# A change to a kernel

A Trainium2 kernel in raw Bass. Each change is traced through the code before it is run; then its result is given, and at the end why.

## The inputs

From the reference program:

~~~python
kernel_name = 'mk_adj_resnorm_d1_adj_r2_fb7ef5'
~~~

The reference program's inputs, by name, type and shape:

~~~text
x: float32 [128, 128, 384]
adj: float32 [128, 128, 128]
L0_gnn_Wl: float32 [2, 384, 384]
L0_gnn_bl: float32 [2, 384]
L0_gnn_Ws: float32 [2, 384, 384]
L0_gnn_bs: float32 [2, 384]
L0_gnn_Wr: float32 [2, 384, 384]
L0_gnn_br: float32 [2, 384]
L0_gnn_ln_w: float32 [2, 384]
L0_gnn_ln_b: float32 [2, 384]
~~~

## The kernel

This version passes the check below. Parts that the changes do not touch are left out, as marked.

~~~python
from contextlib import ExitStack
import concourse.bass as bass
from concourse import mybir
F32 = mybir.dt.float32
F32R = mybir.dt.float32r
ALU = mybir.AluOpType
ACT = mybir.ActivationFunctionType
AX = mybir.AxisListType
P = 128
B = 32
UP, LOW, SELF = range(3)
HI, LO = range(2)
TERMS = [(HI, HI), (LO, HI), (HI, LO)]
NEGMAX, EXPSUM, ADJSUM, DENOM, DIAG, COLS = range(6)
ATTN_EPS = 1e-10
GNN_EPS = 1e-12
OUT_EPS = 1e-5
MOST = 3.4e38
def graph_block(nc: bass.Bass, xT: bass.AP, x: bass.AP, adj: bass.AP, WT: bass.AP, bias: bass.AP,
                gain_cols: bass.AP, shift_cols: bass.AP, gain_row: bass.AP, shift_row: bass.AP, out: bass.AP):
    G, N, D = x.shape
    C = D // P
    assert N == P and D == C * P and G % 4 == 0 and G >= 16
    SCALE = float(D) ** -0.5
    FIRST, LAST = 8, G - 4
    UNROLL = 4
    END = G + 5
    with ExitStack() as ctx:
        def sb(name, shape, dtype=F32):
            return ctx.enter_context(nc.sbuf_tensor(name, shape, dtype))
# ... lines 31 to 34 left out
        w_raw = sb("w_raw", [P, 2, 3, C, D])
        w = sb("w", [P, 2, 3, 2, C, D], F32R)
        bias_all = sb("bias_all", [P, 2, 3, D])
        gain1 = sb("gain1", [P, C])
        shift1 = sb("shift1", [P, C])
        gain2 = sb("gain2", [P, D])
        shift2 = sb("shift2", [P, D])
        ident = sb("ident", [P, P])
        ident_r = sb("ident_r", [P, P], F32R)
        sides = sb("sides", [P, 2, P])
        neg_half = sb("neg_half", [P, 1])
        xt_raw = sb("xt_raw", [P, 2, C, N])
        xn = sb("xn", [P, 2, D])
        adj_tile = [sb("adj_layer1", [P, 2, N]), sb("adj_layer2", [P, 2, N])]
        hT = [sb("hT_layer1", [P, 2, 2, C, N], F32R), sb("hT_layer2", [P, 2, 2, C, N], F32R)]
        cross = [sb(f"cross{k}", [P, N], F32R) for k in (1, 2)]
        U = [sb(f"scores{k}", [P, N]) for k in (1, 2)]
        A = [sb(f"attn{k}", [P, N]) for k in (1, 2)]
        diag_scratch = [sb(f"diag_scratch{k}", [P, N]) for k in (1, 2)]
        AT = [sb(f"attnT{k}", [P, 2, N]) for k in (1, 2)]
        AT_split = [sb(f"attnT_split{k}", [P, 2, 2, N], F32R) for k in (1, 2)]
        A_blocks = sb("attn_blocks", [P, 2, 2, N])
        AT_whole = sb("attnT_whole", [P, 2, N])
        rows_blocks = sb("rows_blocks", [P, D])
        rowsT = sb("rowsT", [P, C, N])
        proj = [sb(f"proj{k}", [P, 3, D]) for k in (1, 2)]
        proj_split = [sb(f"proj_split{k}", [P, 2, 2, D], F32R) for k in (1, 2)]
# ... lines 62 to 72 stand in the diff
        o = sb("o", [P, 2, D])
        p_proj = bank("p_proj", [P, 3, 512])
        p_gather = [bank("p_gather1", [P, 512]), bank("p_gather2", [P, 512])]
        p_score = [bank("p_score1", [P, 4, N]), bank("p_score2", [P, 4, N])]
        E = [p_score[0][:, 2, :], p_score[1][:, 2, :]]
        p_rows = bank("p_rows", [P, 4, N])
        p_attnT = p_rows[:, 3, :]
# ... lines 80 to 86 stand in the diff
        s_const = sem("s_const")
        s_xt = [sem("s_xt_even"), sem("s_xt_odd")]
        s_xn = [sem("s_xn_even"), sem("s_xn_odd")]
        s_adj = [[sem("s_adj1_even"), sem("s_adj1_odd")], [sem("s_adj2_even"), sem("s_adj2_odd")]]
        s_out = [sem("s_out_even"), sem("s_out_odd")]
        s_attn_out = [sem("s_attn_out_even"), sem("s_attn_out_odd")]
        s_attn_in = [sem("s_attn_in_even"), sem("s_attn_in_odd")]
        s_rows_out = [sem("s_rows_out_even"), sem("s_rows_out_odd")]
        s_rows_in = [sem("s_rows_in_even"), sem("s_rows_in_odd")]
# ... lines 96 to 103 left out
        s_lo = per_layer("s_lo")
        s_parts = per_layer("s_parts")
        s_score = per_layer("s_score")
        s_cross = per_layer("s_cross")
        s_negmax = per_layer("s_negmax")
        s_exp = per_layer("s_exp")
        s_attn = per_layer("s_attn")
        s_diag = per_layer("s_diag")
        s_denom2 = per_layer("s_denom2")
        s_attn_blocks = per_layer("s_attn_blocks")
        s_attnT = sem("s_attnT")
        s_side = per_layer("s_side")
        s_side_hi = per_layer("s_side_hi")
        s_side_lo = per_layer("s_side_lo")
# ... lines 118 to 122 left out
        s_proj_lo = per_layer("s_proj_lo")
        s_gather = per_layer("s_gather")
        s_whole = per_layer("s_whole")
        s_stats = per_layer("s_stats")
        s_moments = per_layer("s_moments")
        s_veps = per_layer("s_veps")
        s_rstd = per_layer("s_rstd")
        s_nbias = sem("s_nbias")
        s_normed = sem("s_normed")
        s_rows_blocks = sem("s_rows_blocks")
        s_normedT = sem("s_normedT")
        s_relu = sem("s_relu")
        s_scaled = sem("s_scaled")
        s_shifted = sem("s_shifted")
        s_y = sem("s_y")
# ... lines 138 to 140 left out
        s_y_nbias = sem("s_y_nbias")
        s_y_veps = sem("s_y_veps")
        s_o = sem("s_o")
        def live(i, b):
            return not isinstance(i, int) or 0 <= b < G
        def done(eng, s, b):
            if not isinstance(b, int) or b >= 0:
                eng.wait_ge(s, b + 1)
        def moved(eng, pair, b, slot):
# ... lines 150 to 158 stand in the diff
            first = 0 if live(i, i + 1) and not direct(i, 0, i + 1) else 1
            last = 2 if live(i, i - 3) and not direct(i, 1, i - 3) else 1
            return first, last
        def done_apart(eng, s, b):
            count = b + 1 if isinstance(b, int) else eng.snap(b + 1)
            eng.wait_ge(s_setup, 5)
            eng.wait_ge(s, count)
        def low_projections(op, eng, k, b):
            done(eng, s_proj_hi[k], b)
            op.tensor_tensor(proj_split[k][:, LO], proj[k][:, UP:LOW + 1, :],
# ... lines 169 to 174 stand in the diff
            for i in range(FIRST):
                iteration(i, i % 2)
            with eng.Fori(FIRST, LAST - UNROLL + 1, UNROLL) as i:
                for n in range(UNROLL):
# ... lines 179 to 186 stand in the diff
            for b in (0, 1, 2):
                if b == 2:
                    done(sp, s_lo[0], 0)
                sp.dma_start(xt_raw[:, b % 2], xT[b]).then_inc(s_xt[b % 2], 16)
                if b == 0:
                    for which in range(3):
                        sp.dma_start(w_raw[:, 0, which], WT[0, :, which]).then_inc(s_w[0][which], 16)
                if b < 2:
                    sp.dma_start(adj_tile[0][:, b], adj[b]).then_inc(s_adj[0][b], 16)
                if b == 1:
                    sp.dma_start(bias_all[:, 0], bias[0].partition_broadcast(P)).then_inc(s_bias[0], 16)
                    for which in range(3):
                        sp.dma_start(w_raw[:, 1, which], WT[1, :, which]).then_inc(s_w[1][which], 16)
                    sp.dma_start(bias_all[:, 1], bias[1].partition_broadcast(P)).then_inc(s_bias[1], 16)
                    sp.dma_start(gain1[:], gain_cols).then_inc(s_const, 16)
                    sp.dma_start(shift1[:], shift_cols).then_inc(s_const, 16)
                    sp.dma_start(gain2[:], gain_row.partition_broadcast(P)).then_inc(s_const, 16)
# ... lines 204 to 216 stand in the diff
            def load_attn(i, slot):
# ... lines 218 to 231 stand in the diff
                                 blocks[s][:, first:last]).then_inc(s_attn_in[slot], 16)
# ... lines 233 to 247 stand in the diff
            sp.dma_start(adj_tile[0][:, 0], adj[2]).then_inc(s_adj[0][0], 16)
            def iteration(i, p):
                q = 1 - p
                if live(i, i + 3):
                    done(sp, s_lo[0], i + 1)
                    sp.dma_start(xt_raw[:, q], xT[i + 3]).then_inc(s_xt[q], 16)
                if live(i, i - 1):
                    done(sp, s_attn[1], i - 3)
                    sp.dma_start(adj_tile[1][:, q], adj[i - 1]).then_inc(s_adj[1][q], 16)
                if live(i, i - 1) and not direct_rows(i, i - 1):
                    store_rows(i - 1, q)
                store_attn(i, p)
                if live(i, i - 3):
# ... lines 261 to 267 stand in the diff
                    sp.dma_start(adj_tile[0][:, q], adj[i + 3]).then_inc(s_adj[0][q], 16)
                if live(i, i - 5):
                    done(sp, s_o, i - 5)
                    sp.dma_start(out[i - 5], o[:, q]).then_inc(s_out[q], 16)
            run(sp, iteration)
            moved(sp, s_out, G - 2, 0)
            moved(sp, s_out, G - 1, 1)
        @block.tensor
        def _(pe):
            def score_step(k, slot, n):
                return nc.tensor.matmul(p_score[k][:, HI:LO + 1, :], hT[k][:, slot, HI, n, :],
                                        hT[k][:, slot, HI:LO + 1, n, :], start=(n == 0), stop=(n == C - 1))
            def project_step(k, slot, which, n):
                c, (mv, st) = n // 3, TERMS[n % 3]
                return nc.tensor.matmul(p_proj[:, which, 0:D], hT[k][:, slot, st, c, :],
                                        w[:, k, which, mv, c, :], start=(n == 0), stop=(n == 8))
            def project_and_score(i, k, b, slot, other, b_other, slot_other, b_before, first, last_part,
                                  b_gather=None):
                project, score = live(i, b), live(i, b_other)
                if project:
                    before, b_last = (1 - k, b_before) if live(i, b_before) else (k, b - 1)
                    done(pe, s_biased[before], b_last)
                for n in range(18):
                    if project:
                        if isinstance(b, int) and b == 0 and n % 3 == 0:
                            pe.wait_ge(s_w_lo[k], n // 3 + 1)
                        last = project_step(k, slot, UP + n // 9, n % 9)
                    if score and n == first:
                        done(pe, s_lo[other], b_other)
                        done(pe, s_diag[other], b_other - 1)
                    if score and n >= first and (n - first) % 2 == 0 and (n - first) // 2 < C:
                        step = score_step(other, slot_other, (n - first) // 2)
                        if (n - first) // 2 == C - 1:
                            step.then_inc(s_parts[other], 1)
                    if b_gather is not None and n == 16:
                        gather(k, b_gather)
                    if score and n == last_part:
                        done(pe, s_cross[other], b_other)
                        nc.tensor.matmul(p_score[other][:, HI, :], cross[other][:], ident_r[:], start=False,
                                         stop=True, skip_group_check=True).then_inc(s_score[other], 1)
                if project:
                    last.then_inc(s_proj[k], 1)
                    if direct(i, k, b):
                        done(pe, s_attn[k], b)
                        if k == 1:
                            done(pe, s_lo[1], G - 1)
                        nc.tensor.transpose(p_attnT, A[k][:], ident[:]).then_inc(s_attnT, 1)
                    done(pe, s_self_biased[before], b_last)
                    if isinstance(b, int) and b == 0:
                        pe.wait_ge(s_w_lo[k], 3 * C)
                    for n in range(9):
                        last = project_step(k, slot, SELF, n)
                    last.then_inc(s_self[k], 1)
# ... lines 321 to 330 stand in the diff
            pe.wait_ge(s_setup, 5)
            pe.wait_ge(s_ident_r, 1)
            pe.wait_ge(s_ident_p, 2)
# ... lines 334 to 354 stand in the diff
        @block.vector
        def _(dve):
            def row_moments(k, b, slot):
                done(dve, s_self_biased[k], b)
# ... lines 359 to 398 stand in the diff
                nc.vector.bn_aggr(moments[:, 2], stats6[:, 2]).then_inc(s_y_moments, 1)
                done(dve, s_y_moments, b)
                nc.vector.tensor_scalar(veps[:, 2:3], moments[:, 2, 1:2], OUT_EPS, None, ALU.add)
                nc.vector.tensor_scalar(neg_mean[:, 2:3], moments[:, 2, 0:1], -1.0, None,
                                        ALU.mult).then_inc(s_y_veps, 1)
            def low_rows(b, slot):
                done(dve, s_hi[1], b)
                nc.vector.tensor_tensor(hT[1][:, slot, LO], relu_T, hT[1][:, slot, HI].bitcast(F32),
                                        ALU.subtract).then_inc(s_lo[1], 1)
            def add_bias(k, b, sides_too):
                if isinstance(b, int) and b == 0:
                    dve.wait_ge(s_bias[k], 16)
                if sides_too:
                    done(dve, s_proj[k], b)
                    nc.vector.tensor_tensor(proj[k][:, UP:LOW + 1, :], p_proj[:, UP:LOW + 1, 0:D],
                                            bias_all[:, k, UP:LOW + 1, :], ALU.add).then_inc(s_biased[k], 1)
                else:
                    done(dve, s_self[k], b)
                    nc.vector.tensor_tensor(proj[k][:, SELF, :], p_proj[:, SELF, 0:D],
                                            bias_all[:, k, SELF, :], ALU.add).then_inc(s_self_biased[k], 1)
# ... lines 419 to 442 stand in the diff
                dve.wait_ge(s_w_hi[k][which], 1)
                nc.vector.tensor_tensor(w[:, k, which, LO], w_raw[:, k, which],
                                        w[:, k, which, HI].bitcast(F32), ALU.subtract).then_inc(s_w_lo[k], C)
            dve.wait_ge(s_setup, 5)
            nc.vector.tensor_copy(ident_r[:], ident[:]).then_inc(s_ident_r, 1)
            for k in range(2):
                nc.vector.tensor_copy(ident_p[k], ident[:]).then_inc(s_ident_p, 1)
            dve.wait_ge(s_ident_p, 2)
            dve.wait_ge(s_w[0][UP], 16)
            for c in range(C):
                nc.vector.tensor_copy(w[:, 0, UP, HI, c], w_raw[:, 0, UP, c]).then_inc(s_w_hi[0][UP], 1)
                dve.wait_ge(s_w_hi[0][UP], c + 1)
                nc.vector.tensor_tensor(w[:, 0, UP, LO, c], w_raw[:, 0, UP, c],
                                        w[:, 0, UP, HI, c].bitcast(F32), ALU.subtract).then_inc(s_w_lo[0], 1)
            low_weights(0, LOW)
            done(dve, s_score[0], 0)
            scaled_scores(0, 0, 0)
            low_weights(0, SELF)
            mask(0, 0, 0, 0)
# ... lines 462 to 520 stand in the diff
            def cross_scores(k, b):
                done(act, s_parts[k], b)
# ... lines 523 to 530 stand in the diff
                nc.scalar.activation(AT_split[k][:, HI], AT[k][:], ACT.Copy).then_inc(s_side_hi[k], 1)
            def high_projections(k, b):
                done(act, s_biased[k], b)
                nc.scalar.activation(proj_split[k][:, HI], proj[k][:, UP:LOW + 1, :],
                                     ACT.Copy).then_inc(s_proj_hi[k], 1)
            def normalise(which, rows_in, rows_out, s_rows):
                nc.scalar.activation(rows_out, rows_in, ACT.Identity, bias=nbias[:, which:which + 1],
                                     scale=rstd[:, which:which + 1]).then_inc(s_rows, 1)
            def relu_rows(i, b, slot):
                if isinstance(i, int) and b == 0:
                    act.wait_ge(s_const, 64)
                done(act, s_lo[1], b - 1)
                if direct_rows(i, b):
                    done(act, s_normedT, 0)
                    rows_in = relu_T
                else:
                    act.wait_ge(s_rows_in[slot], (b - slot) * 32 + 64)
                    rows_in = rowsT[:]
                for c in range(C):
# ... lines 550 to 562 stand in the diff
                normalise(2, y[:], o[:, q, :], s_o)
            def high_input(b, slot):
                moved(act, s_xt, b, slot)
                done(act, s_self[0], b - 2)
                nc.scalar.activation(hT[0][:, slot, HI], xt_raw[:, slot], ACT.Copy).then_inc(s_hi[0], 1)
            def high_weights(k, which):
                act.wait_ge(s_w[k][which], 16)
                nc.scalar.activation(w[:, k, which, HI], w_raw[:, k, which],
                                     ACT.Copy).then_inc(s_w_hi[k][which], 1)
            high_input(0, 0)
            cross_scores(0, 0)
            high_weights(0, LOW)
            high_weights(0, SELF)
            exponentials(0, 0, 0)
            squared_denominators(0, 0, 0)
            def iteration(i, p):
                q = 1 - p
                if isinstance(i, int) and i == 0:
# ... lines 581 to 588 stand in the diff
                    done(act, s_nbias, i - 1)
# ... lines 590 to 618 stand in the diff
        def _(pool):
            def cut_sides(k, b):
                nc.gpsimd.tensor_tensor(AT[k][:], AT_whole[:, k].unsqueeze(1).broadcast_to([P, 2, N]), sides[:],
                                        ALU.mult).then_inc(s_side[k], 1)
            def low_sides(k, b):
                done(pool, s_side_hi[k], b)
                nc.gpsimd.tensor_tensor(AT_split[k][:, LO], AT[k][:], AT_split[k][:, HI].bitcast(F32),
                                        ALU.subtract).then_inc(s_side_lo[k], 1)
            def reciprocal_root(which):
                return nc.gpsimd.tensor_tensor(rstd[:, which:which + 1], veps[:, which:which + 1], neg_half[:],
                                               ALU.pow)
            def negative_bias(which):
                return nc.gpsimd.tensor_tensor(nbias[:, which:which + 1], neg_mean[:, which:which + 1],
                                               rstd[:, which:which + 1], ALU.mult)
            def deviation_layer1(b):
                done(pool, s_veps[0], b)
# ... lines 635 to 637 left out
            def deviation_layer2(b):
                done(pool, s_veps[1], b)
# ... lines 640 to 645 left out
            def low_input(b, slot):
                done(pool, s_hi[0], b)
                nc.gpsimd.tensor_tensor(hT[0][:, slot, LO], xt_raw[:, slot], hT[0][:, slot, HI].bitcast(F32),
                                        ALU.subtract).then_inc(s_lo[0], 1)
            nc.gpsimd.memset(ident[:], 0.0).then_inc(s_setup, 1)
# ... lines 651 to 653 left out
            nc.gpsimd.affine_select(out=ident[:], in_=ident[:], compare_op=ALU.not_equal, fill=1.0, base=0,
                                    pattern=[[-1, P]], channel_multiplier=1).then_inc(s_setup, 1)
            nc.gpsimd.affine_select(out=sides[:, UP, :], in_=sides[:, UP, :], compare_op=ALU.is_gt, fill=0.0,
                                    base=0, pattern=[[-1, P]], channel_multiplier=1).then_inc(s_setup, 1)
            nc.gpsimd.affine_select(out=sides[:, LOW, :], in_=sides[:, LOW, :], compare_op=ALU.is_gt,
# ... lines 659 to 662 left out
            def iteration(i, p):
                q = 1 - p
                if isinstance(i, int) and i == 0:
                    low_input(1, 1)
                if live(i, i - 4) and not by_vector(i, 1, i - 4):
                    low_projections(nc.gpsimd, pool, 1, i - 4)
                if attn_layers(i - 1)[0] < attn_layers(i - 1)[1]:
                    pool.wait_ge(s_attn_in[q], attn_moves(i - 1, q) * 4)
                if live(i, i - 4) and not direct(i, 1, i - 4):
                    cut_sides(1, i - 4)
# ... lines 673 to 676 left out
                if live(i, i) and not direct(i, 0, i):
                    cut_sides(0, i)
# ... lines 679 to 682 left out
                if live(i, i) and not by_vector(i, 0, i):
                    low_projections(nc.gpsimd, pool, 0, i)
# ... lines 685 to 689 left out
def kernel(x, adj, L0_gnn_Wl, L0_gnn_bl, L0_gnn_Ws, L0_gnn_bs, L0_gnn_Wr, L0_gnn_br, L0_gnn_ln_w, L0_gnn_ln_b):
# ... lines 691 to 693 left out
    G, N, D = x.shape
    C = D // P
    W = np.stack([L0_gnn_Wl, L0_gnn_Wr, L0_gnn_Ws], axis=1)
    W = W.reshape(2, 3, D, C, P).transpose(0, 4, 1, 3, 2)
    arrays = {
        "xT": np.asarray(x).reshape(G, N, C, P).transpose(0, 3, 2, 1),
# ... lines 700 to 702 left out
        "bias": np.stack([L0_gnn_bl, L0_gnn_br, L0_gnn_bs], axis=1),
        "gain_cols": np.asarray(L0_gnn_ln_w)[0].reshape(C, P).T,
        "shift_cols": np.asarray(L0_gnn_ln_b)[0].reshape(C, P).T,
# ... lines 706 to 712 left out
    args.append(nc.dram_tensor("out", (G, N, D), F32, kind="ExternalOutput").ap())
# ... lines 714 to 716 left out
~~~

## The check

Each version is built for the chip and then run in the instruction-level simulator with its race detector on. The run must end, and the outputs must be finite and agree with the reference within bounds. A version can fail by a data race, a semaphore race, a deadlock, NaN or inf, wrong values, a read of memory that it has not written, or a refusal by the build. The simulator fills memory that was never written with NaN and refuses most reads of bytes that still belong to an earlier tile. The race detector takes semaphore waits and drains, with what follows from them, as order. Queue order serves between TensorE's matmuls and transposes, except in the row-tile case below; on another engine it does not order a compute instruction's write after an earlier compute instruction's read, whatever the distance. It also counts as data races, when nothing orders them, two engines on one PSUM bank and 32-partition quadrant, reads included; two matmuls from different row tiles of one tiling mode into one bank and quadrant; and two Pool instructions in which different Q7 cores both read or both write the same 16 partitions, the cores being counted from each operand's start partition. A wait on an engine's compute instruction covers its earlier compute instructions. Most reads of SBUF or PSUM bytes last written under another tensor's name are refused, padding included.

## Change 1, to the kernel above

~~~diff
--- before.py
+++ after.py
@@ -62,11 +62,11 @@
         gathered = sb("gathered", [P, D])
         normed = sb("normed", [P, D])
         stats6 = sb("stats6", [P, 3, 6])
-        rows = [sb(f"rows{k}", [P, 2, COLS]) for k in (1, 2)]
+        rows = [sb(f"rows{k}", [P, 4, COLS]) for k in (1, 2)]
         y = sb("y", [P, D])
         moments = sb("moments", [P, 3, 2])
         neg_mean = sb("neg_mean", [P, 3])
-        eps_units = [sb(f"eps_units{k}", [P, 2]) for k in (1, 2)]
+        eps_units = [sb(f"eps_units{k}", [P, 4]) for k in (1, 2)]
         veps = sb("veps", [P, 3])
         rstd = sb("rstd", [P, 3])
         nbias = sb("nbias", [P, 3])
@@ -80,7 +80,10 @@
         ident_p = [p_score[0][:, 3, :], p_score[1][:, 3, :]]
         attn_mem = [nc.dram_tensor(f"attn_mem_{slot}", (P, 2, N), F32, kind="Internal").ap() for slot in range(2)]
         rows_mem = [nc.dram_tensor(f"rows_mem_{slot}", (P, D), F32, kind="Internal").ap() for slot in range(2)]
-        ctx_rows = [gathered[:], p_gather[1][:, 0:D]]
+        def home(k, b):
+            return p_gather[0] if k == 0 or isinstance(b, int) and b == G - 1 else p_gather[1]
+        def ctx_rows(k, b):
+            return gathered[:] if k == 0 else home(k, b)[:, 0:D]
         relu_T = p_rows[:, 0:C, :]
         s_w = [[sem(f"s_w{k}_{name}") for name in ("up", "low", "self")] for k in (1, 2)]
         s_bias = [sem("s_bias1"), sem("s_bias2")]
@@ -150,9 +153,9 @@
             if not isinstance(b, int) or b >= 0:
                 eng.wait_ge(pair[slot], (b - slot) * 8 + 16)
         def attn_moves(i, slot):
-            return (i - slot) * 8 + 16
+            return (i - slot) * 8 + (16 if slot == 1 else 0)
         def direct(i, k, b):
-            return isinstance(i, int) and (b == 0 if k == 0 else G - 2 <= b < G)
+            return isinstance(i, int) and (0 <= b < 2 if k == 0 else G - 2 <= b < G)
         def direct_rows(i, b):
             return isinstance(i, int) and b == G - 1
         def attn_layers(i):
@@ -169,6 +172,8 @@
                              proj_split[k][:, HI].bitcast(F32), ALU.subtract).then_inc(s_proj_lo[k], 1)
         def last_graph(i):
             return isinstance(i, int) and i == G + 2
+        def draining(i):
+            return isinstance(i, int) and i >= G
         def by_vector(i, k, b):
             return isinstance(i, int) and (0 <= b < 2 if k == 0 else G - 2 <= b < G)
         def run(eng, iteration):
@@ -179,8 +184,13 @@
                     iteration(i + n, n % 2)
             for i in range(LAST, END):
                 iteration(i, i % 2)
-        def col(tile, slot, k):
-            return tile[:, slot, k:k + 1]
+        def row_slot(k, b, slot):
+            return slot + 2 if k == 1 and isinstance(b, int) and b >= G - 2 else slot
+        def col(k, b, slot, which):
+            return rows[k][:, row_slot(k, b, slot), which:which + 1]
+        def units(k, b, slot):
+            slot = row_slot(k, b, slot)
+            return eps_units[k][:, slot:slot + 1]
         block = ctx.enter_context(nc.Block())
         @block.sync
         def _(sp):
@@ -204,13 +214,10 @@
                     sp.dma_start(shift2[:], shift_row.partition_broadcast(P)).then_inc(s_const, 16)
             def store_attn(i, slot):
                 first, last = attn_layers(i)
-                blocks1, blocks2 = i + 1, i - 2
-                if not isinstance(i, int):
-                    blocks1, blocks2 = sp.snap(blocks1), sp.snap(blocks2)
                 if first == 0:
-                    sp.wait_ge(s_attn_blocks[0], blocks1)
-                if last == 2:
-                    sp.wait_ge(s_attn_blocks[1], blocks2)
+                    sp.wait_ge(s_attn_blocks[0], i)
+                elif last == 2:
+                    sp.wait_ge(s_attn_blocks[1], i - 2)
                 if first < last:
                     sp.dma_start(attn_mem[slot][:, first:last], A_blocks[:, slot, first:last]).then_inc(
                         s_attn_out[slot], 16)
@@ -218,14 +225,7 @@
                 first, last = attn_layers(i)
                 if first == last:
                     return
-                moves, cut1, cut2 = attn_moves(i, slot), i + 1, i - 3
-                if not isinstance(i, int):
-                    moves, cut1, cut2 = sp.snap(moves), sp.snap(cut1), sp.snap(cut2)
-                sp.wait_ge(s_attn_out[slot], moves)
-                if first == 0:
-                    sp.wait_ge(s_side[0], cut1)
-                if last == 2 and (not isinstance(i, int) or i >= 4):
-                    sp.wait_ge(s_side[1], cut2)
+                sp.wait_ge(s_attn_out[slot], attn_moves(i, slot))
                 blocks = attn_mem[slot].rearrange("(r a) k (s b) -> s a k r b", a=B, b=B)
                 for s in range(4):
                     sp.dma_start(AT_whole[s * B:(s + 1) * B, first:last, :].rearrange("a k (r b) -> a k r b", b=B),
@@ -233,15 +233,12 @@
             def store_rows(b, slot):
                 done(sp, s_rows_blocks, b)
                 sp.dma_start(rows_mem[slot], rows_blocks[:]).then_inc(s_rows_out[slot], 16)
-            def load_rows(b, slot):
-                moves, read = (b - slot) * 8 + 16, b
-                if not isinstance(b, int):
-                    moves, read = sp.snap(moves), sp.snap(read)
-                sp.wait_ge(s_rows_out[slot], moves)
-                if not isinstance(b, int) or b >= 1:
-                    sp.wait_ge(s_relu, read)
+            def load_rows(i, b, slot):
+                sp.wait_ge(s_rows_out[slot], (b - slot) * 8 + 16)
                 blocks = rows_mem[slot].rearrange("(r a) (c s b) -> s a c r b", a=B, b=B, c=C)
                 for s in range(4):
+                    if s == 3 and live(i, i):
+                        sp.wait_ge(s_side[0], i + 1)
                     sp.dma_start(rowsT[s * B:(s + 1) * B, :, :].rearrange("a c (r b) -> a c r b", b=B),
                                  blocks[s]).then_inc(s_rows_in[slot], 16)
             done(sp, s_diag[0], 0)
@@ -261,7 +258,9 @@
                     done(sp, s_y, i - 5)
                     sp.dma_start(xn[:, q], x[i - 3]).then_inc(s_xn[q], 16)
                 if live(i, i - 1) and not direct_rows(i, i - 1):
-                    load_rows(i - 1, q)
+                    load_rows(i, i - 1, q)
+                if draining(i):
+                    done(sp, s_side[1], i - 4)
                 load_attn(i, p)
                 if live(i, i + 3):
                     done(sp, s_attn[0], i + 1)
@@ -321,10 +320,15 @@
             def gather(k, b):
                 done(pe, s_side_lo[k], b)
                 done(pe, s_proj_lo[k], b)
-                done(pe, s_whole[0] if k == 0 else s_y, b - 1)
+                if k == 0:
+                    done(pe, s_whole[0], b - 1)
+                elif isinstance(b, int) and b == G - 1:
+                    done(pe, s_whole[0], b)
+                else:
+                    done(pe, s_y, b - 1)
                 for side in (UP, LOW):
                     for n, (mv, st) in enumerate(TERMS):
-                        last = nc.tensor.matmul(p_gather[k][:, 0:D], AT_split[k][:, st, side, :],
+                        last = nc.tensor.matmul(home(k, b)[:, 0:D], AT_split[k][:, st, side, :],
                                                 proj_split[k][:, mv, side, :],
                                                 start=(side == UP and n == 0), stop=(side == LOW and n == 2))
                 last.then_inc(s_gather[k], 1)
@@ -334,21 +338,28 @@
             project_and_score(-1, 1, -4, 1, 0, 0, 0, -1, 0, 14)
             def iteration(i, p):
                 q = 1 - p
-                if last_graph(i):
-                    project_and_score(i, 1, i - 3, q, 1, G, 0, i, 0, 14, i - 4)
+                if isinstance(i, int) and i == 0:
+                    project_and_score(0, 0, 0, 0, 0, G, 0, -4, 0, 14)
+                    project_and_score(0, 1, -3, 1, 0, 1, 1, 0, 0, 14)
+                    gather(0, 0)
                     return
-                late = isinstance(i, int) and (i == 0 or i >= G)
-                first, last_part = (10, 17) if late else (0, 14)
-                project_and_score(i, 0, i, p, 0, i + 1, q, i - 4, first, last_part)
+                if draining(i):
+                    if last_graph(i):
+                        project_and_score(i, 1, i - 3, q, 1, G, 0, i, 0, 14, i - 4)
+                        return
+                    project_and_score(i, 1, i - 3, q, 1, i - 2, p, i, 10, 17)
+                    if live(i, i - 1):
+                        done(pe, s_normed, i - 1)
+                        done(pe, s_lo[1], i - 2)
+                        for c in range(C):
+                            last = nc.tensor.transpose(relu_T[:, c, :], normed[:, c * P:(c + 1) * P], ident[:])
+                        last.then_inc(s_normedT, 1)
+                    gather(1, i - 4)
+                    return
+                project_and_score(i, 0, i, p, 0, i + 1, q, i - 4, 0, 14)
                 if live(i, i - 4):
                     gather(1, i - 4)
-                project_and_score(i, 1, i - 3, q, 1, i - 2, p, i, first, last_part)
-                if live(i, i - 1) and direct_rows(i, i - 1):
-                    done(pe, s_normed, i - 1)
-                    done(pe, s_lo[1], i - 2)
-                    for c in range(C):
-                        last = nc.tensor.transpose(relu_T[:, c, :], normed[:, c * P:(c + 1) * P], ident[:])
-                    last.then_inc(s_normedT, 1)
+                project_and_score(i, 1, i - 3, q, 1, i - 2, p, i, 0, 14)
                 if live(i, i):
                     gather(0, i)
             run(pe, iteration)
@@ -359,40 +370,41 @@
                 done(dve, s_diag[k], b)
                 done(dve, s_gather[k], b)
                 nc.vector.scalar_tensor_tensor(
-                    out=ctx_rows[k], in0=proj[k][:, SELF, :], scalar=col(rows[k], slot, DIAG),
-                    in1=p_gather[k][:, 0:D], op0=ALU.mult, op1=ALU.add).then_inc(s_whole[k], 1)
+                    out=ctx_rows(k, b), in0=proj[k][:, SELF, :], scalar=col(k, b, slot, DIAG),
+                    in1=home(k, b)[:, 0:D], op0=ALU.mult, op1=ALU.add).then_inc(s_whole[k], 1)
                 done(dve, s_whole[k], b)
-                nc.vector.bn_stats(stats6[:, k], ctx_rows[k]).then_inc(s_stats[k], 1)
+                nc.vector.bn_stats(stats6[:, k], ctx_rows(k, b)).then_inc(s_stats[k], 1)
                 done_apart(dve, s_stats[k], b)
                 nc.vector.bn_aggr(moments[:, k], stats6[:, k]).then_inc(s_moments[k], 1)
             def row_variance(k, b, slot):
                 done(dve, s_moments[k], b)
                 done(dve, s_denom2[k], b)
-                return nc.vector.tensor_scalar(veps[:, k:k + 1], eps_units[k][:, slot:slot + 1], GNN_EPS,
+                return nc.vector.tensor_scalar(veps[:, k:k + 1], units(k, b, slot), GNN_EPS,
                                                moments[:, k, 1:2], ALU.mult, ALU.add)
             def normalise_layer1(i, q):
                 row_moments(0, i - 1, q)
                 row_variance(0, i - 1, q)
                 nc.vector.tensor_scalar(neg_mean[:, 0:1], moments[:, 0, 0:1], -1.0, None,
                                         ALU.mult).then_inc(s_veps[0], 1)
-            def centre_layer2(i):
+            def centre_layer2(i, b):
                 if isinstance(i, int) and i == 4:
                     dve.wait_ge(s_const, 64)
-                nc.vector.scalar_tensor_tensor(out=ctx_rows[1], in0=ctx_rows[1], scalar=moments[:, 1, 0:1],
+                nc.vector.scalar_tensor_tensor(out=ctx_rows(1, b), in0=ctx_rows(1, b), scalar=moments[:, 1, 0:1],
                                                in1=gain2[:], op0=ALU.subtract,
                                                op1=ALU.mult).then_inc(s_scaled, 1)
             def output_rows(i, p):
                 b = i - 4
                 done(dve, s_rstd[1], b)
                 done(dve, s_scaled, b)
-                nc.vector.scalar_tensor_tensor(out=ctx_rows[1], in0=ctx_rows[1], scalar=rstd[:, 1:2],
+                nc.vector.scalar_tensor_tensor(out=ctx_rows(1, b), in0=ctx_rows(1, b), scalar=rstd[:, 1:2],
                                                in1=shift2[:], op0=ALU.mult, op1=ALU.add).then_inc(s_shifted, 1)
                 done(dve, s_shifted, b)
                 moved(dve, s_xn, b, p)
                 done(dve, s_o, b - 1)
-                nc.vector.scalar_tensor_tensor(out=y[:], in0=ctx_rows[1], scalar=0.0,
+                nc.vector.scalar_tensor_tensor(out=y[:], in0=ctx_rows(1, b), scalar=0.0,
                                                in1=xn[:, p, :], op0=ALU.max,
                                                op1=ALU.add).then_inc(s_y, 1)
+            def output_moments(b):
                 done(dve, s_y, b)
                 nc.vector.bn_stats(stats6[:, 2], y[:]).then_inc(s_y_stats, 1)
                 done_apart(dve, s_y_stats, b)
@@ -419,24 +431,24 @@
             def scaled_scores(k, b, slot):
                 nc.vector.tensor_tensor_reduce(U[k][:], p_score[k][:, HI, :], cross[k][:].bitcast(F32), -SCALE,
                                                MOST, ALU.add, ALU.min,
-                                               col(rows[k], slot, NEGMAX)).then_inc(s_negmax[k], 1)
+                                               col(k, b, slot, NEGMAX)).then_inc(s_negmax[k], 1)
             def mask(i, k, b, slot):
                 done(dve, s_exp[k], b)
                 moved(dve, s_adj[k], b, slot)
                 nc.vector.tensor_tensor_reduce(A[k][:], E[k], adj_tile[k][:, slot, :], 1.0, 0.0, ALU.mult,
-                                               ALU.add, col(rows[k], slot, ADJSUM)).then_inc(s_attn[k], 1)
+                                               ALU.add, col(k, b, slot, ADJSUM)).then_inc(s_attn[k], 1)
                 done(dve, s_attn[k], b)
                 if not direct(i, k, b):
                     nc.vector.transpose(A_blocks[:, 1 - slot, k], A[k][:]).then_inc(s_attn_blocks[k], 1)
             def diagonal(k, b, slot):
                 done(dve, s_attn[k], b)
                 nc.vector.tensor_tensor_reduce(diag_scratch[k][:], A[k][:], ident_p[k], 1.0, 0.0, ALU.mult,
-                                               ALU.add, col(rows[k], slot, DIAG)).then_inc(s_diag[k], 1)
+                                               ALU.add, col(k, b, slot, DIAG)).then_inc(s_diag[k], 1)
             def block_rows(b):
                 done(dve, s_normed, b)
                 nc.vector.transpose(rows_blocks[:], normed[:]).then_inc(s_rows_blocks, 1)
             def cut_sides(k, b):
-                done(dve, s_attnT, 0 if k == 0 else b - G + 3)
+                done(dve, s_attnT, b if k == 0 else b - G + 4)
                 nc.vector.tensor_tensor(AT[k][:], p_attnT.unsqueeze(1).broadcast_to([P, 2, N]), sides[:],
                                         ALU.mult).then_inc(s_side[k], 1)
             def low_weights(k, which):
@@ -462,59 +474,86 @@
             diagonal(0, 0, 0)
             def iteration(i, p):
                 q = 1 - p
+                if draining(i):
+                    drain(i, p, q)
+                    return
                 if live(i, i - 1):
                     normalise_layer1(i, q)
                 if live(i, i - 2):
                     low_rows(i - 2, p)
                 if live(i, i - 3):
                     mask(i, 1, i - 3, q)
+                if isinstance(i, int) and i == 0:
+                    add_bias(0, 0, True)
+                    cut_sides(0, 0)
+                    add_bias(0, 0, False)
+                    low_projections(nc.vector, dve, 0, 0)
                 if live(i, i + 1):
                     done(dve, s_score[0], i + 1)
                 if live(i, i - 3):
                     diagonal(1, i - 3, q)
                 if live(i, i + 1):
                     scaled_scores(0, i + 1, q)
-                if live(i, i):
+                if not isinstance(i, int) or i > 0:
                     add_bias(0, i, True)
-                if live(i, i) and direct(i, 0, i):
-                    cut_sides(0, i)
-                if live(i, i - 1) and not direct_rows(i, i - 1):
+                if isinstance(i, int) and i == 1:
+                    cut_sides(0, 1)
+                if live(i, i - 1):
                     block_rows(i - 1)
                 if live(i, i + 1):
                     mask(i, 0, i + 1, q)
                     diagonal(0, i + 1, q)
-                if live(i, i):
+                if not isinstance(i, int) or i > 0:
                     add_bias(0, i, False)
-                if by_vector(i, 0, i):
-                    low_projections(nc.vector, dve, 0, i)
                 if isinstance(i, int) and i == 1:
-                    low_weights(1, LOW)
-                if last_graph(i):
-                    add_bias(1, i - 3, True)
-                    cut_sides(1, i - 3)
+                    low_projections(nc.vector, dve, 0, 1)
                 if live(i, i - 4):
                     row_moments(1, i - 4, p)
-                if last_graph(i):
+                    row_variance(1, i - 4, p).then_inc(s_veps[1], 1)
+                    centre_layer2(i, i - 4)
+                    output_rows(i, p)
+                if live(i, i - 2):
+                    done(dve, s_score[1], i - 2)
+                if live(i, i - 3):
+                    add_bias(1, i - 3, True)
+                if live(i, i - 2):
+                    scaled_scores(1, i - 2, p)
+                if live(i, i - 4):
+                    output_moments(i - 4)
+                if live(i, i - 3):
+                    add_bias(1, i - 3, False)
+                if isinstance(i, int) and i in (1, 2):
+                    for which in (UP, LOW) if i == 1 else (SELF,):
+                        low_weights(1, which)
+            def drain(i, p, q):
+                if live(i, i - 1):
+                    normalise_layer1(i, q)
+                if live(i, i - 2):
+                    low_rows(i - 2, p)
+                if i == G:
+                    mask(i, 1, i - 3, q)
+                    diagonal(1, i - 3, q)
+                if live(i, i - 3):
+                    done(dve, s_proj_lo[1], i - 4)
+                    add_bias(1, i - 3, True)
+                    if direct(i, 1, i - 3):
+                        cut_sides(1, i - 3)
+                if live(i, i - 2):
+                    done(dve, s_score[1], i - 2)
+                    scaled_scores(1, i - 2, p)
+                    mask(i, 1, i - 2, p)
+                    diagonal(1, i - 2, p)
+                if by_vector(i, 1, i - 3):
                     low_projections(nc.vector, dve, 1, i - 3)
+                if live(i, i - 4):
+                    row_moments(1, i - 4, p)
+                if live(i, i - 3):
                     add_bias(1, i - 3, False)
                 if live(i, i - 4):
                     row_variance(1, i - 4, p).then_inc(s_veps[1], 1)
-                    centre_layer2(i)
+                    centre_layer2(i, i - 4)
                     output_rows(i, p)
-                if live(i, i - 2):
-                    done(dve, s_score[1], i - 2)
-                if live(i, i - 3) and not last_graph(i):
-                    add_bias(1, i - 3, True)
-                if live(i, i - 2):
-                    scaled_scores(1, i - 2, p)
-                if live(i, i - 3) and not last_graph(i):
-                    if direct(i, 1, i - 3):
-                        cut_sides(1, i - 3)
-                    add_bias(1, i - 3, False)
-                    if by_vector(i, 1, i - 3):
-                        low_projections(nc.vector, dve, 1, i - 3)
-                if isinstance(i, int) and i < 2:
-                    low_weights(1, UP if i == 0 else SELF)
+                    output_moments(i - 4)
             run(dve, iteration)
         @block.scalar
         def _(act):
@@ -523,8 +562,8 @@
                 nc.scalar.activation(cross[k][:], p_score[k][:, LO, :], ACT.Copy).then_inc(s_cross[k], 1)
             def exponentials(k, b, slot):
                 done(act, s_negmax[k], b)
-                nc.scalar.activation(E[k], U[k][:], ACT.Exp, bias=col(rows[k], slot, NEGMAX),
-                                     scale=-1.0, accum_out=col(rows[k], slot, EXPSUM)).then_inc(s_exp[k], 1)
+                nc.scalar.activation(E[k], U[k][:], ACT.Exp, bias=col(k, b, slot, NEGMAX),
+                                     scale=-1.0, accum_out=col(k, b, slot, EXPSUM)).then_inc(s_exp[k], 1)
             def high_sides(k, b):
                 done(act, s_side[k], b)
                 done(act, s_gather[k], b - 1)
@@ -550,13 +589,14 @@
                     last = nc.scalar.activation(relu_T[:, c, :], rows_in[:, c, :], ACT.Relu,
                                                 bias=shift1[:, c:c + 1], scale=gain1[:, c:c + 1])
                 last.then_inc(s_relu, 1)
+            def high_rows(b, slot):
                 done(act, s_relu, b)
                 done(act, s_self[1], b - 2)
                 nc.scalar.activation(hT[1][:, slot, HI], relu_T, ACT.Copy).then_inc(s_hi[1], 1)
             def squared_denominators(k, b, slot):
                 done(act, s_attn[k], b)
-                nc.scalar.activation(eps_units[k][:, slot:slot + 1], col(rows[k], slot, EXPSUM), ACT.Square,
-                                     bias=col(rows[k], slot, ADJSUM), scale=ATTN_EPS).then_inc(s_denom2[k], 1)
+                nc.scalar.activation(units(k, b, slot), col(k, b, slot, EXPSUM), ACT.Square,
+                                     bias=col(k, b, slot, ADJSUM), scale=ATTN_EPS).then_inc(s_denom2[k], 1)
             def finish(i, q):
                 moved(act, s_out, i - 7, q)
                 done(act, s_y_nbias, i - 5)
@@ -581,8 +621,10 @@
                     high_input(1, 1)
                 if live(i, i - 2):
                     relu_rows(i, i - 2, p)
-                if live(i, i + 1):
+                if live(i, i + 1) and not (isinstance(i, int) and i == 0):
                     cross_scores(0, i + 1)
+                if live(i, i - 2):
+                    high_rows(i - 2, p)
                 if live(i, i - 4):
                     high_sides(1, i - 4)
                 if live(i, i - 1):
@@ -590,29 +632,39 @@
                     if not direct_rows(i, i - 1):
                         done(act, s_rows_blocks, i - 2)
                     normalise(0, gathered[:], normed[:], s_normed)
+                if isinstance(i, int) and i == 0:
+                    high_sides(0, 0)
+                    high_projections(0, 0)
+                    cross_scores(0, 1)
                 if live(i, i + 1):
                     exponentials(0, i + 1, q)
-                if live(i, i):
+                if live(i, i) and not (isinstance(i, int) and i == 0):
                     high_sides(0, i)
                     high_projections(0, i)
                 if live(i, i + 2):
                     high_input(i + 2, p)
                 if live(i, i + 1):
                     squared_denominators(0, i + 1, q)
-                if live(i, i - 3):
+                if live(i, i - 3) and (not draining(i) or i == G):
                     squared_denominators(1, i - 3, q)
-                if live(i, i - 5):
+                if live(i, i - 5) and not draining(i):
                     finish(i, q)
                 if live(i, i - 2):
                     cross_scores(1, i - 2)
                 if live(i, i - 3):
+                    if draining(i):
+                        done(act, s_gather[1], i - 4)
                     high_projections(1, i - 3)
                 if live(i, i - 2):
                     exponentials(1, i - 2, p)
-                if isinstance(i, int) and i == 0:
+                if draining(i) and live(i, i - 2):
+                    squared_denominators(1, i - 2, p)
+                if live(i, i - 5) and draining(i):
+                    finish(i, q)
+                if isinstance(i, int) and i == 1:
                     high_weights(1, UP)
                     high_weights(1, LOW)
-                if isinstance(i, int) and i == 1:
+                if isinstance(i, int) and i == 2:
                     high_weights(1, SELF)
             run(act, iteration)
         @block.gpsimd
~~~

### Trace

1. Hunks in order.
 - `rows` and `eps_units` grow from 2 to 4 slots.
 - `home(k, b)` and `ctx_rows(k, b)` choose a gather bank. Layer 2's graph G-1 uses `p_gather[0]`.
 - `attn_moves` counts 16 less for slot 0. `direct` now covers layer 1 graphs 0 and 1.
 - `draining`, `row_slot` and `units` are new, and `col` takes other arguments.
 - `store_attn` drops its snaps and one of two waits. `load_attn` drops both `s_side` waits. `load_rows` drops its `s_relu` wait and gains an `s_side[0]` wait before its fourth DMA. SP gains `done(sp, s_side[1], i - 4)` while draining.
 - PE gets a new iteration 0 and a new drain. There `gather(1, i - 4)` moves behind the projection of graph i-3.
 - DVE uses the new helpers. The count in `cut_sides` changes, iterations 0 and 1 are reordered, `output_moments` is split out, and `drain` is new.
 - ACT splits off `high_rows` and reorders iteration 0 and the drain.

2. Do the move counts still agree? At i=0, graph 1 is direct and layer 2 is not live, so nothing moves. i=1, slot 1: (1-1)*8+16 = 16, the first move. i=2, slot 0: 2*8+0 = 16, also the first. i=G, slot 0: 8G, which is G/2 moves at i=2,4,...,G. i=G+1 has `last` 1, so no move. The counts agree.

3. Is one wait enough in `store_attn`? At i=8 it waits for `s_attn_blocks[0] >= 8`. Blocks exist from graph 2 on, so graph 9 is the eighth. DVE runs `mask(i, 1, i - 3, q)` before `mask(i, 0, i + 1, q)`, and a wait on an engine's compute instruction covers its earlier ones. At i=G-1 and i=G the `elif` waits for i-2, the count of graph i-3. Enough.

4. AT_whole is overwritten by `load_attn(i)`; who guards the earlier read? For i=1..G-1, `load_rows` waits for `s_side[0] >= i + 1`. Pool's `cut_sides(1, i - 4)` stands before `cut_sides(0, i)`, so both reads are covered. At i=G, `load_rows` is skipped and the draining wait asks for `s_side[1] >= G-3`, the count of graph G-4. Guarded.

5. `rowsT` without the `s_relu` wait: `s_rows_out` follows `s_rows_blocks`, which follows `s_normed` of i-1. ACT issues that normalise after `relu_rows(i, i - 2, p)`, so the old reader has finished. That closes it.

6. `s_side[0]` has two producers. DVE cuts graphs 0 and 1, Pool graph 2 on. Pool's cut of graph 2 waits for `s_attn_in[1]`, whose DMAs SP issues after `s_side[0] >= 2`. Ordered, so no semaphore race there.

7. Iteration 0: can it hang? PE projects graph 0 and transposes A[0] (`s_attnT` 1). DVE cuts at count 1, ACT runs `high_sides`, `high_projections` and `cross_scores(0, 1)`. PE's second call has `project` false, and its score steps wait for `s_lo[0] >= 2` and `s_diag[0] >= 1`, both made without PE's later work. `gather(0, 0)` waits for parts that DVE and Pool make. DVE's `done(dve, s_score[0], 1)` follows the low projections. No cycle.

8. Iteration G: PE's projection of G-3 waits at n=10 for `s_diag[1]` of G-3, made by DVE just before, and at n=17 for ACT's `cross_scores(1, G-2)`. The gather of G-4 needs `s_y` of G-5, from iteration G-1. ACT's `done(act, s_gather[1], i - 4)` stands after the cross copy, so PE can reach the gather. No cycle. With four row slots, the columns of G-2 and G-1 (slots 2 and 3) do not meet those of G-4 and G-3.

9. `home(1, G-1)` is `p_gather[0]`. The gather waits for `done(pe, s_whole[0], b)` with b=G-1, the last layer 1 read of that bank. Closed.

10. AT[1] is a single buffer, `[P, 2, N]`, per layer. At i=G+1 DVE runs `cut_sides(1, G-2)`, which writes AT[1]. In the same iteration Pool cuts graph G-3 into AT[1], ACT reads it in `high_sides(1, G-3)`, and Pool reads it in `low_sides(1, G-3)`: `AT_split[k][:, LO], AT[k][:], ...`. What makes DVE's write follow each of these?
 - DVE's waits before the write: `s_hi[1]` of G-1, `s_proj_lo[1]` of G-3, `s_proj[1]` of G-2, and `s_attnT >= 3` (b-G+4 = 2).
 - Pool's `low_projections` of G-3 stands before its `cut_sides(1, i - 4)`, so `s_proj_lo[1]` covers neither Pool access.
 - PE's n=17 step waits for `s_cross[1]` of G-1. ACT issues that copy after `high_sides(1, G-3)`, which waits for `s_side[1]` of G-3. The Pool cut and ACT's read are therefore ordered, and so are the two increments of `s_side[1]`.
 - Pool's `low_sides` waits for `s_side_hi[1]` and then increments `s_side_lo[1]`. The printed waiter on that is `gather(1, G-3)`, which in the new drain stands after the whole of `project_and_score(i, 1, i - 3, q, 1, i - 2, p, i, 10, 17)`, including its transpose.

11. Might another path cover the Pool read? PE before the transpose also waits for `s_attn[1]` of G-2 (DVE, iteration G), `s_lo[1]` of G-1 (DVE after ACT's `high_rows`), `s_diag[1]` of G-2, and `s_biased[1]` of G-3. None follows Pool's low cut of G-3. ACT's `done(act, s_gather[1], i - 4)` stands after `cross_scores(1, i - 2)`, too late for n=17. DVE's `s_rstd[1]` wait is in `output_rows`, after the cut. Lines 673 to 676 of Pool are left out, but `low_sides(1, G-3)` needs the cut above them, and no printed wait reaches a Pool instruction behind that cut. The old PE order had `gather(1, i - 4)` before this projection, which gave the order through `s_side_lo[1]`.

12. The next trip differs. At i=G+2 the gather of G-2 is passed as `b_gather` and runs at n=16, before the transpose, so the cut of G-1 follows `s_side_lo[1]` of G-2. The gap is at G+1 only.

13. Remaining places. `p_attnT` at G+2 waits for `s_attn[1]` of G-1, whose mask stands after DVE's read of the former transpose. `s_proj_lo[1]` passes from Pool to DVE behind `done(dve, s_proj_lo[1], i - 4)`. Layer 2 weights on DVE at iterations 1 and 2 precede the first use at i=3. Operands stay legal: Pool still has no PSUM operand.

14. Weighing: counts, hangs and banks close. One access stays open, DVE's write of AT[1] for graph G-2 against Pool's read of AT[1] for graph G-3. Timing may separate them, but for these two the detector counts only waits and drains. The forecast is a data race in the drain. What doubt remains lies in the left-out Pool lines.

Verdict before the run: it fails with a data race (chance of passing: 17 in 100).

### Result

The version failed with a data race.

~~~text
RaceCondition: Single-core race (core 0)
WRITE(attnT2) without proper synchronization with prior op READ(attnT2) which is Pool instruction #1526, but this WRITE is only synchronized with Pool instructions through #1525.
Prior Instruction I-4367 :  PL TensorTensor wait:S[s_side_hi2]>=126 out=[dt.float32r@attnT_split2_set+256:[[512, 128], [1, 256]]] in=[dt.float32@attnT2_set:[[256, 128], [1, 256]], dt.float32@attnT_split2_set:[[512, 128], [1, 256]]] op=AluOpType.subtract  update:S[s_side_lo2]++1
Current Instruction I-3189 : DVE TensorTensor wait:S[s_attnT]>=3 out=[dt.float32@attnT2_set:[[256, 128], [1, 256]]] in=[dt.float32@p_rows_set+384:[[512, 128], [0, 2], [1, 128]], dt.float32@sides_set:[[256, 128], [1, 256]]] op=AluOpType.mult  update:S[s_side2]++1
~~~

## Trying a fix

Step 10 found this: Pool #1526 is `low_sides(1, G-3)`, waiting for 126 = G-2; DVE's cut at `s_attnT` 3 covers only #1525. The cut needs `s_side_lo[1]`. Separately, at i = G+4, PE's gather and SP's drain wait demand count G+1; both need `live` guards.

~~~diff
--- before.py
+++ after.py
@@ -260,5 +260,5 @@
                 if live(i, i - 1) and not direct_rows(i, i - 1):
                     load_rows(i, i - 1, q)
-                if draining(i):
+                if draining(i) and live(i, i - 4):
                     done(sp, s_side[1], i - 4)
                 load_attn(i, p)
@@ -355,5 +355,6 @@
                             last = nc.tensor.transpose(relu_T[:, c, :], normed[:, c * P:(c + 1) * P], ident[:])
                         last.then_inc(s_normedT, 1)
-                    gather(1, i - 4)
+                    if live(i, i - 4):
+                        gather(1, i - 4)
                     return
                 project_and_score(i, 0, i, p, 0, i + 1, q, i - 4, 0, 14)
@@ -538,4 +539,5 @@
                     add_bias(1, i - 3, True)
                     if direct(i, 1, i - 3):
+                        done(dve, s_side_lo[1], i - 4)
                         cut_sides(1, i - 3)
                 if live(i, i - 2):
~~~

At G+1 the new wait puts DVE's write after Pool's read. ACT's `high_sides` and Pool's cut need nothing from DVE behind that wait, so no cycle shows. At G+2 the gather already required the same count before the transpose. The two guards stop waits for a graph G that does not exist. The left-out Pool lines and a further hidden race in the drain are the remaining risks; a pass is likely. Chance of passing: 83 in 100.

The patched version passed the check.

The run confirms that all three hunks together pass; none was tested alone, and the patched version was not run on a chip. The patch cures both the race and the hang at the end. At G+1 it gives up the overlap of Pool's low cut of G-3 with DVE's cut of G-2 and with the DVE work queued behind that cut. By the printed code the wait could also stand on PE, before its transpose; that was not run.

## Why change 1 failed

The rule is the check's: a write after another engine's read needs waits that reach that read. In the passing kernel `gather(1, i - 4)` stood before the projection and its transpose, so DVE's wait on the transpose also followed Pool's low cut.

The second fault has its own rule: a wait for a count that no instruction ever brings about hangs. Layer 2's cuts raise `s_side[1]` and its low cuts raise `s_side_lo[1]` once per graph, G times in all. The loop runs on to i = G+4 for the last output, where i-4 is G. The old PE line was guarded by `live(i, i - 4)`, and the old SP had no drain wait.

The Trainium skill's architecture page says that engines run in parallel and that unsynchronised access to one memory is a real hazard. A chip could therefore compute wrong low halves if DVE overtook Pool; not run.

The trace in hindsight. Steps 10 and 11 decided it: they named the buffer, both instructions, the two graphs and the moved gather that used to give the order. Step 12's limit to iteration G+1 fits the reported count. The order of Pool's cut and low cut lay in left-out lines 673 to 676, which the trace said; the adjacent instruction numbers agree with its inference.

Step 14 was false where it said that hangs close. Steps 4, 7 and 8 looked at no iteration past G for the new waits of SP and PE, and at G+4 both ask for a graph that does not exist. The race was reported first, so no run showed that hang; it follows from the printed loop bounds and the two unguarded waits. The result does not test the other closed steps directly, but the patched version keeps their code apart from the two guards and one wait, and passes.

To carry over. When a consumer such as a gather is moved behind another step, list every buffer whose release went through its waits, and check that the next writer on another engine still follows each reader, by a wait on that reader or, for a compute reader, on a later compute instruction or drain of its engine, directly or through other waits. Then trace each new or moved wait at the last iteration too, where its graph may no longer exist.
